# A change to a kernel

A Trainium2 kernel in raw Bass. Each change is traced through the code before it is run; then its result is given, and at the end why.

## The inputs

From the reference program:

~~~python
kernel_name = 'mk_gnn_ffn_d2_gnn_r16_b7a4e7'
~~~

The reference program's inputs, by name, type and shape:

~~~text
x: float32 [6250, 256]
src: int32 [100000]
dst: int32 [100000]
edge_attr_64: float32 [100000, 64]
L0_gnn_W_fc: float32 [256, 256]
L0_gnn_W_e: float32 [64, 256]
L0_gnn_attn_h: float32 [8, 32]
L0_gnn_attn_e: float32 [8, 32]
L0_gnn_attn_t: float32 [8, 32]
L0_gnn_bias: float32 [8, 32]
L0_ffn_sW1: float32 [256, 256]
L0_ffn_sb1: float32 [256]
L0_ffn_sW2: float32 [256, 128]
L0_ffn_sb2: float32 [128]
L0_ffn_sW3: float32 [128, 256]
L0_ffn_sb3: float32 [256]
L0_ffn_eW1: float32 [4, 256, 128]
L0_ffn_eb1: float32 [4, 128]
L0_ffn_eW2: float32 [4, 128, 64]
L0_ffn_eb2: float32 [4, 64]
L0_ffn_eW3: float32 [4, 64, 256]
L0_ffn_eb3: float32 [4, 256]
L0_ffn_gW: float32 [256, 4]
L0_ffn_gb: float32 [4]
L1_gnn_W_src: float32 [256, 256]
L1_gnn_gamma: float32 [256]
L1_gnn_beta: float32 [256]
L1_ffn_router_w: float32 [32, 256]
L1_ffn_router_b: float32 [32]
L1_ffn_W1: float32 [32, 256, 64]
L1_ffn_b1: float32 [32, 64]
L1_ffn_W2: float32 [32, 64, 256]
L1_ffn_b2: float32 [32, 256]
~~~

## The kernel

This version passes the check below. Parts that the changes do not touch are left out, as marked.

~~~python
from contextlib import ExitStack, contextmanager
import concourse.bass as bass
from concourse import mybir
fp32 = mybir.dt.float32
bf16 = mybir.dt.bfloat16
i32 = mybir.dt.int32
u32 = mybir.dt.uint32
ALU = mybir.AluOpType
ACT = mybir.ActivationFunctionType
AX = mybir.AxisListType
P = 125
N, E, D = 6250, 100000, 256
NT = N // P
ES = E // P
KD = D // 128
H0, HD = 8, 32
# ... lines 17 to 22 left out
UT = 16
EPS = 1e-5
SLOPE = 0.2
LOW = -1.0e30
# ... lines 27 to 29 left out
ds = bass.ds
def hold(eng, sem, value, pace):
    eng.wait_ge(sem, value)
    eng.sem_inc(pace, 1)
# ... lines 34 to 47 left out
def program(nc, x, src, dst, edge_attr, W_fc, W_e, attn_h, attn_e, attn_t, bias, sW1, sb1, sW2, sb2, sW3, sb3,
# ... lines 49 to 60 left out
    with ctx:
        def sb(stack, name, shape, dt=fp32):
            return stack.enter_context(nc.sbuf_tensor(name, shape, dt))
# ... lines 64 to 69 left out
        def gather_sem(name):
            return ctx.enter_context(nc.semaphore(name))
# ... lines 72 to 78 left out
                    def _(sp):
                        for one in current[-1][1]:
                            sp.sem_clear(one)
                current.pop()
        def sems(name, n):
            return [sem(f"{name}{k}") for k in range(n)]
        sem.gather = lambda name, n=1: [gather_sem(f"{name}{k}") for k in range(n)]
        pace = {e: ctx.enter_context(nc.semaphore(f"pace_{e}")) for e in ("pe", "act", "dve", "pool", "sp")}
# ... lines 87 to 89 left out
        iota = sb(ctx, "iota", [128, 128])
# ... lines 91 to 98 left out
        RELT = sb(ctx, "RELT", [P, ES])
# ... lines 100 to 102 left out
        with phase(), ExitStack() as s:
            X = sb(s, "X0", [P, NT * D])
            constants(nc, sem, ident, iota, below, ones, epsc)
            embed_nodes(nc, sb, ps, sem, sems, pace, x, W_fc, attn_h, attn_t, X, MEAN, RSTD, ident, epsc, FT, ETD)
        with phase():
            prepare_edges(nc, sb, ps, sem, sems, pace, src, dst, edge_attr, W_e, attn_e, ident, iota, below,
                          ETD, STARTD, PRED, CONTD, RANKD, DEG, RDEG, FIRSTI, RANKI, SRCT, RELT, BASEI)
        with phase(), ExitStack() as s:
            ACC = sb(s, "ACC0", [128, KD * NR])
            attend(nc, sb, ps, sem, sems, pace, FT, PRED, CONTD, ident, iota, SRCT, RELT, BASEI, ACC)
            rank_rows(nc, sb, ps, sem, sems, pace, "a", ident, None, ACC, RSUMD)
        X = sb(ctx, "X", [P, NT * D])
        with phase():
            add_attention(nc, sb, sem, sems, pace, x, RSUMD, RANKI, bias, X)
# ... lines 117 to 119 left out
        with phase(), ExitStack() as s:
            norm_stats(nc, sb, sem, "c", X, MEAN, RSTD, epsc)
            store_normed(nc, sb, sem, sems, pace, X, MEAN, RSTD, XND)
            ACC = sb(s, "ACC1", [128, KD * NR])
            sum_segments(nc, sb, ps, sem, sems, pace, "b", XND, iota, SRCT, RELT, BASEI, ACC)
# ... lines 125 to 131 left out
def constants(nc, sem, ident, iota, below, ones, epsc):
# ... lines 133 to 147 left out
def norm_stats(nc, sb, sem, tag, X, MEAN, RSTD, epsc):
    stats_done, sd_done = sem(f"stats_done_{tag}"), sem(f"sd_done_{tag}")
    with ExitStack() as s:
# ... lines 151 to 153 left out
        with nc.Block() as block:
# ... lines 155 to 167 left out
            def _(act):
                act.wait_ge(stats_done, 1)
                nc.scalar.activation(SD[:, :], MV[:, :, 1], ACT.Sqrt, bias=epsc[0:P, :]).then_inc(sd_done, 1)
def embed_nodes(nc, sb, ps, sem, sems, pace, x, W_fc, attn_h, attn_t, X, MEAN, RSTD, ident, epsc, FT, ETD):
    x_in, w_in = sem("x_in"), sem("w_in")
    with ExitStack() as s:
# ... lines 174 to 179 left out
            def _(sp):
                sp.dma_start(W[:, :, 0:D], W_fc.rearrange("(k p) n -> p k n", p=128)).then_inc(w_in, 16)
                sp.dma_start(AH[:, :], attn_h.rearrange("h d -> (h d)").partition_broadcast(128)).then_inc(w_in, 16)
                sp.dma_start(AT[:, :], attn_t.rearrange("h d -> (h d)").partition_broadcast(128)).then_inc(w_in, 16)
                xv = x.rearrange("(p i) d -> p (i d)", i=NT)
                sp.dma_start(X[0:112, :], xv[0:112, :], max_dma_last_dim=4096).then_inc(x_in, 16)
                sp.dma_start(X[112:P, :], xv[112:P, :], max_dma_last_dim=4096).then_inc(x_in, 16)
                sp.wait_ge(w_in, 48)
                sp.wait_ge(x_in, 32)
            @block.vector
            def _(dve):
                dve.wait_ge(w_in, 48)
                for n, a in enumerate((AH, AT)):
                    for k in range(KD):
                        nc.vector.tensor_tensor(TMP[:, :], W[:, k, 0:D], a[:, :], ALU.mult)
                        dve.drain()
                        nc.vector.tensor_reduce(W[:, k, D + n * H0:D + (n + 1) * H0],
                                                TMP[:, :].rearrange("p (h d) -> p h d", d=HD), AX.X, ALU.add)
                        dve.drain()
# ... lines 199 to 211 left out
        with nc.Block() as block:
            @block.vector
            def _(dve):
                with dve.Fori(0, NT // GT) as g:
                    for k in range(GT):
                        hold(dve, xn_free[k], g + 1, pace["dve"])
                        i = g * GT + k
                        nc.vector.tensor_scalar(xn[k][:, :], X[:, ds(i * D, D)], MEAN[:, ds(i, 1)],
                                                RSTD[:, ds(i, 1)], ALU.subtract, ALU.mult).then_inc(xn_ready[k], 1)
# ... lines 221 to 240 left out
            def _(act):
                for k in range(GT):
                    act.sem_inc(row_free[k], 1)
                with act.Fori(0, NT // GT) as g:
                    for k in range(GT):
                        hold(act, t_ready[k], g + 1, pace["act"])
                        nc.scalar.activation(xnT[k][:, :], pT[k][:, 0:2 * P], ACT.Copy).then_inc(xT_ready[k], 1)
                    for k in range(GT):
                        hold(act, f_ready[k], g + 1, pace["act"])
                        hold(act, stored[k], g * 32 + 32, pace["act"])
                        nc.scalar.activation(row[k][:, :], pF[k][0:P, 0:WX], ACT.Copy).then_inc(row_ready[k], 1)
# ... lines 252 to 266 left out
def prepare_edges(nc, sb, ps, sem, sems, pace, src, dst, edge_attr, W_e, attn_e, ident, iota, below,
                  ETD, STARTD, PRED, CONTD, RANKD, DEG, RDEG, FIRSTI, RANKI, SRCT, RELT, BASEI):
    C = 16
    NCH = ES // C
    with ExitStack() as s:
        V = sb(s, "V", [P, ES * H0])
# ... lines 273 to 276 left out
        with ExitStack() as t:
            QI = sb(t, "QI", [QB, ES // QB, P], i32)
            QF = sb(t, "QF", [QB, ES // QB, P])
            ebuf = [sb(t, f"ebuf{k}", [P, C * DE]) for k in range(2)]
            eT = [sb(t, f"eT{k}", [128, C // 2 * P]) for k in range(2)]
            hotA = [sb(t, f"hotA{k}", [P, C, P], bf16) for k in range(2)]
            hotB = [sb(t, f"hotB{k}", [P, C, NT], bf16) for k in range(2)]
# ... lines 284 to 291 left out
            pS = [ps(t, f"pS{k}", [128, 512]) for k in range(2)]
# ... lines 293 to 338 left out
                def _(pe):
                    pe.wait_ge(prep, 2)
                    for b in range(ES // QB):
                        if b:
                            pe.wait_ge(qc, b)
                        nc.tensor.transpose(pQ[0:P, 0:QB], QF[:, b, :], ident[0:QB, 0:QB]).then_inc(qt, 1)
            e_in, e_free = sems("attr_in", 2), sems("attr_free", 2)
            tr, cp = sems("attr_T", 2), sems("attr_Tcopied", 2)
            sc, sc_free = sems("edge_scores", 2), sems("edge_scores_free", 2)
            hot, hot_free = sems("hot", 2), sems("hot_free", 2)
            ev = edge_attr.rearrange("(p j) d -> p (j d)", j=ES)
            with nc.Block() as block:
                @block.sync
                def _(sp):
                    with sp.Fori(0, NCH // 2) as g:
                        for k in range(2):
                            hold(sp, e_free[k], g + 1, pace["sp"])
                            j = (g * 2 + k) * (C * DE)
                            sp.dma_start(ebuf[k][:, :], ev[:, ds(j, C * DE)]).then_inc(e_in[k], 16)
                @block.tensor
                def _(pe):
# ... lines 360 to 365 stand in the diff
                        for k in range(2):
                            hold(pe, e_in[k], g * 16 + 16, pace["pe"])
                            for m in range(C // 2):
# ... lines 369 to 372 left out
                            hold(pe, hot[k], g + 1, pace["pe"])
                            for m in range(C):
                                last = nc.tensor.matmul(pH[0:P, 0:NT], hotA[k][:, m, :], hotB[k][:, m, :],
                                                        start=False, stop=False, skip_group_check=True)
                            last.then_inc(hot_free[k], 1)
                            hold(pe, cp[k], g + 1, pace["pe"])
                            pe.sem_inc(e_free[k], 1)
                            hold(pe, sc_free[k], g + 1, pace["pe"])
                            for m in range(C // 2):
                                last = nc.tensor.matmul(pS[k][0:P, m * 2 * H0:(m + 1) * 2 * H0],
                                                        eT[k][:, m * P:(m + 1) * P], VB[:, :], start=True, stop=True)
                            last.then_inc(sc[k], 1)
# ... lines 385 to 387 left out
                def _(act):
# ... lines 389 to 401 stand in the diff
                            hold(dve, hot_free[k], g + 1, pace["dve"])
                            for to, a, w in ((hotA, DA, P), (hotB, DB, NT)):
                                last = nc.vector.tensor_tensor(
# ... lines 405 to 412 stand in the diff
            UN = sb(t, "UN", [P, NT])
# ... lines 414 to 437 left out
                def _(pe):
                    pe.wait_ge(tot, 1)
                    for n in range(2):
                        last = nc.tensor.matmul(pQ[0:P, n:n + 1], below[0:P, 0:P], TOT[:, n:n + 1], start=True, stop=True)
                    last.then_inc(pre, 1)
# ... lines 443 to 467 left out
        with ExitStack() as t:
# ... lines 469 to 472 left out
            OFF = sb(t, "OFF", [P, 1])
# ... lines 474 to 484 left out
            with nc.Block() as block:
                @block.gpsimd
                def _(pool):
                    pool.indirect_dma_start(C0[:, :], None, ETD[:, :],
                                            bass.IndirectOffsetOnAxis(ap=DXI[:, 1:2], axis=0)).then_inc(c0_in, 16)
                @block.sync
                def _(sp):
# ... lines 492 to 501 left out
                    sp.dma_start(PRED.rearrange("(p j) h -> p (j h)", j=ES), V[:, :]).then_inc(out_, 16)
                    sp.wait_ge(out_, 32)
                @block.tensor
                def _(pe):
                    pe.wait_ge(rtot, 1)
                    nc.tensor.matmul(pR[0][0:P, 0:1], below[0:P, 0:P], TOTR[:, :], start=True, stop=True).then_inc(rpre, 1)
                    for b in range(ES // QB):
                        pe.wait_ge(rq_done, 1)
                        if b >= 2:
                            pe.wait_ge(rtc, b - 1)
                        nc.tensor.transpose(pR[b % 2][0:P, 0:QB], RQ[:, b, :], ident[0:QB, 0:QB]).then_inc(rt, 1)
                @block.vector
                def _(dve):
                    nc.vector.tensor_tensor(CONT[:, :], DX[:, 1:ES + 1], DX[:, 0:ES], ALU.is_equal).then_inc(c_done, 1)
# ... lines 516 to 525 left out
                    nc.vector.tensor_scalar(RK[:, :], RK[:, :], OFF[:, :], None, ALU.add).then_inc(rk_done, 1)
# ... lines 527 to 531 left out
                    nc.vector.tensor_tensor(V[:, :], V[:, :], F[:, :], ALU.add).then_inc(v_done, 1)
# ... lines 533 to 539 left out
                    for b in range(ES // QB):
                        dve.wait_ge(rt, b + 1)
                        nc.vector.tensor_copy(RELT[:, b * QB:(b + 1) * QB], pR[b % 2][0:P, 0:QB]).then_inc(rtc, 1)
def attend(nc, sb, ps, sem, sems, pace, FT, PRED, CONTD, ident, iota, SRCT, RELT, BASEI, ACC):
    NCH = ES // UT
    SL = 3
    HT = UT // 2
    RW = D + H0
    with ExitStack() as s:
        G = [sb(s, f"G{k}", [P, UT, RW]) for k in range(SL)]
        idx = [sb(s, f"aidx{k}", [P, UT], i32) for k in range(SL)]
        HOT = [sb(s, f"AHOT{k}", [P, UT, P]) for k in range(SL)]
# ... lines 552 to 554 left out
        SC = sb(s, "SCT", [P, H0, UT])
# ... lines 556 to 569 left out
        R = {n: sb(s, f"R_{n}", [H0, UT]) for n in ("pw", "pc", "mn", "d0", "d1", "ta", "sb", "sn", "al", "be", "aw", "an")}
# ... lines 571 to 581 left out
        NBK = 4
# ... lines 583 to 587 left out
            def _(sp):
                cv = CONTD.rearrange("(c m j) -> m c j", m=UT, j=P)
                for h in range(H0):
                    sp.dma_start(CONTU[h * UT:(h + 1) * UT, 0:NCH * P].rearrange("m (c j) -> m c j", j=P), cv).then_inc(ld, 16)
                sp.wait_ge(ld, 16 * H0)
# ... lines 593 to 632 left out
        g_free, idx_ready, pre_free = sem("arows_free"), sem("aidx_ready"), sem("pre_free")
        e_ready, u_ready, v_ready, x_ready = sem("scores_T"), sem("scores_U"), sem("scores_less_max"), sem("scores_exp")
        pen_ready, q_ready, qs_ready = sem("pen_ready"), sem("ends_ready"), sem("ends_by_head")
        xa_ready, xe_ready, s_ready, su_ready = sem("chain_args"), sem("chain_exp"), sem("shares_ready"), sem("shares_U")
        a_ready, at_ready, att_ready = sem("attn_U"), sem("attn_T"), sem("attn_ready")
        hot, hot_free, w_ready = sem("ahot"), sem("ahot_free"), sem("aweighted")
        fc_ready, val_ready = sems("firsts_ready", 2), sems("firsts_done", 2)
        prod, pfree = sems("aprod", NBK), sems("abank_free", NBK)
# ... lines 641 to 645 left out
        with nc.Block() as block:
            @block.gpsimd
            def _(pool):
                def gather(c, k, i, more=True):
                    hold(pool, g_free, c * WG + 1, pace["pool"])
                    nc.gpsimd.tensor_copy(idx[k][:, :], SRCT[:, ds(c * UT, UT)]).then_inc(idx_ready, 1)
# ... lines 652 to 660 left out
            def _(sp):
                pv = PRED.rearrange("(t p) h -> p t h", p=P)
                def load(c, k, i, more=True):
                    hold(sp, pre_free, c + 1, pace["sp"])
                    sp.dma_start(PRE[k][:, :, :], pv[:, ds(c * UT, UT), :]).then_inc(pre_in[k], 16)
                sp.sem_inc(pre_free, SL)
                rotate(sp, NCH, SL, lambda c, k, i: None, load)
            @block.scalar
            def _(act):
                regs = [[act.alloc_register(f"abase{h}_{m}") for m in range(HT)] for h in range(2)]
                acc = ACC[:, :].rearrange("p (c r) -> p c r", c=KD)
                def penalties(c):
                    nc.scalar.activation(CT[:, :], CONTU[:, ds(c * P, P + 1)], ACT.Copy)
                    nc.scalar.activation(PEN[:, :], CONTU[:, ds(c * P, P + 1)], ACT.Identity, bias=LOWC[:, :],
                                         scale=-LOW).then_inc(pen_ready, 1)
                def exponentials(c):
                    hold(act, v_ready, c + 1, pace["act"])
                    nc.scalar.activation(U["ex"][:, :], U["m"][:, :], ACT.Exp).then_inc(x_ready, 1)
                def chain(c):
                    hold(act, xa_ready, c + 1, pace["act"])
                    nc.scalar.activation(XA[:, :, :], XA[:, :, :], ACT.Exp).then_inc(xe_ready, 1)
                def attention(c):
                    hold(act, at_ready, c + 1, pace["act"])
                    nc.scalar.activation(ATT[:, :, :], pV[0:P, 0:128].rearrange("p (h m) -> p h m", m=UT),
                                         ACT.Copy).then_inc(att_ready, 1)
                def first(c, k, i):
                    act.sem_inc(fc_ready[1], 1)
                    for step in (penalties, exponentials, chain, attention):
                        step(c)
                def finish(h, n):
                    hold(act, val_ready[h], n, pace["act"])
                    for j in range(HT):
                        r = act.snap(regs[h][j], min_val=0, max_val=N - 1)
                        nc.scalar.activation(acc[:, :, ds(r, 1)], VAL[h][:, :, j:j + 1], ACT.Copy)
                def rest(c, k, i, more):
                    steps = {0: penalties, 3: exponentials, 9: chain}
                    for h in range(2):
                        act.load(regs[h], BASEI[0:1, ds(c * UT + h * HT, HT)])
                        for j in range(HT):
# ... lines 700 to 703 left out
                            hold(act, prod[b], c * CPB + m // NBK + 1, pace["act"])
# ... lines 705 to 707 left out
                            nc.scalar.activation(LC[h][:, :, j:j + 1], acc[:, :, ds(r, 1)], ACT.Copy)
                            nc.scalar.activation(FC[h][:, :, j:j + 1], sums[:, :, 0:1], ACT.Copy)
                            nc.scalar.activation(acc[:, :, ds(r + 1, P - 1)], sums[:, :, 1:P], ACT.Copy).then_inc(pfree[b], 1)
                        hold(act, pfree[NBK - 1], c * CPB + (h + 1) * (CPB // 2) + 1, pace["act"])
                        act.sem_inc(fc_ready[h], 1)
# ... lines 713 to 722 left out
            def _(pe):
                pe.sem_inc(g_free, SL * WG)
                pe.sem_inc(hot_free, SL)
                for b in range(NBK):
                    pe.sem_inc(pfree[b], 1)
# ... lines 728 to 731 left out
                def ends(c):
                    hold(pe, q_ready, c + 1, pace["pe"])
                    nc.tensor.matmul(pQ[0:H0, 0:6 * UT], HSEL[:, :], Q[:, :, :].rearrange("p q m -> p (q m)"),
                                     start=True, stop=True).then_inc(qs_ready, 1)
                def shares(c):
# ... lines 737 to 742 left out
                    last.then_inc(su_ready, 1)
# ... lines 744 to 749 left out
                def rest(c, k, i, more):
                    steps = {0: scores, 5: ends}
                    hold(pe, hot, c * 2 + 2, pace["pe"])
                    for m in range(UT):
# ... lines 754 to 758 left out
                        hold(pe, pfree[b], c * CPB + m // NBK + 1, pace["pe"])
                        for f in range(KD):
                            last = nc.tensor.matmul(pA[b][:, f * P:(f + 1) * P], G[k][:, m, f * 128:(f + 1) * 128],
                                                    HOT[k][:, m, :], start=True, stop=True)
                        last.then_inc(prod[b], 1)
                        if m % WB == WB - 1:
                            hold(pe, prod[b], c * CPB + m // NBK + 1, pace["pe"])
                            pe.sem_inc(g_free, 1)
                    pe.sem_inc(hot_free, 1)
# ... lines 768 to 772 left out
            def _(dve):
                def scores(c, k, i):
# ... lines 775 to 778 left out
                    dve.sem_inc(pre_free, 1)
                    nc.vector.scalar_tensor_tensor(SC[:, :, :], SC[:, :, :], SLOPE, SC[:, :, :], ALU.mult,
# ... lines 781 to 794 stand in the diff
                    dve.drain()
                    nc.vector.tensor_tensor(U["m"][:, :], U["f"][:, :], U["b"][:, :], ALU.max)
                    dve.drain()
# ... lines 798 to 804 stand in the diff
                    dve.drain()
                    for n, v in ((MQ, U["f"][:, P - 1:P]), (SQ, U["fs"][:, P - 1:P]), (FQ, U["b"][:, 0:1]),
# ... lines 807 to 811 left out
                    dve.drain()
                    nc.vector.tensor_tensor(U["m"][:, :], U["m"][:, :], U["bs"][:, :], ALU.add)
# ... lines 814 to 820 stand in the diff
                    nc.vector.tensor_scalar(R["pc"][:, :], QS[:, CQ, :], 1.0, -LOW, ALU.subtract, ALU.mult)
                    nc.vector.tensor_copy(WP[:, 1:UT + 1], QS[:, WQ, :])
# ... lines 823 to 831 left out
                    nc.vector.tensor_tensor(XA[:, 1, :], QS[:, FQ, :], R["mn"][:, :], ALU.subtract)
                    dve.drain()
# ... lines 834 to 840 stand in the diff
                    dve.drain()
                    nc.vector.tensor_tensor_scan(TR[:, 1:UT + 1], R["d0"][:, :], R["d1"][:, :], TR[:, 0:1], ALU.mult, ALU.add)
# ... lines 843 to 853 left out
                    nc.vector.tensor_tensor(R["aw"][:, :], R["al"][:, :], WP[:, 0:UT], ALU.mult)
                    dve.drain()
# ... lines 856 to 862 stand in the diff
                    dve.drain()
                    nc.vector.scalar_tensor_tensor(U["rest"][:, :], U["first"][:, :], BU1[:, 0:1], U["rest"][:, :],
                                                   ALU.mult, ALU.add)
                    dve.drain()
                    nc.vector.tensor_tensor(U["a"][:, :], U["a"][:, :], U["rest"][:, :], ALU.mult).then_inc(a_ready, 1)
                    nc.vector.tensor_copy(AL[k][:, :, :, :],
# ... lines 869 to 882 stand in the diff
                    dve.drain()
# ... lines 884 to 920 left out
def sum_segments(nc, sb, ps, sem, sems, pace, tag, TABLE, iota, SRCT, RELT, BASEI, ACC):
    K = 8
# ... lines 923 to 940 stand in the diff
                            pool.indirect_dma_start(G[k][m][:, :], None, TABLE[:, :],
                                                    bass.IndirectOffsetOnAxis(ap=idx[k][:, m:m + 1], axis=0)
# ... lines 943 to 982 stand in the diff
                            dve.drain()
def rank_rows(nc, sb, ps, sem, sems, pace, tag, ident, weight, ACC, RSUMD):
    K = 5
    with ExitStack() as s:
# ... lines 987 to 993 left out
        with nc.Block() as block:
            @block.scalar
            def _(act):
                v = ACC[:, :].rearrange("p (c r) -> p c r", c=KD)
                for k in range(K):
                    act.sem_inc(t_ready[k], 1)
                with act.Fori(0, NT // K) as g:
                    for k in range(K):
                        hold(act, t_ready[k], g + 1, pace["act"])
                        nc.scalar.activation(col[k][:, :].rearrange("p (c r) -> p c r", c=KD),
                                             v[:, :, ds((g * K + k) * P, P)], ACT.Copy).then_inc(c_ready[k], 1)
            @block.tensor
            def _(pe):
                if weight is not None:
                    pe.wait_ge(w_in, 16)
                with pe.Fori(0, NT // K) as g:
# ... lines 1010 to 1021 left out
            def _(dve):
                for k in range(K):
                    dve.sem_inc(r_ready[k], 1)
                with dve.Fori(0, NT // K) as g:
                    for k in range(K):
                        hold(dve, t_ready[k], g + 2, pace["dve"])
                        hold(dve, r_out[k], g * 16 + 16, pace["dve"])
                        nc.vector.tensor_copy(row[k][:, :], pT[k][0:P, 0:D]).then_inc(r_ready[k], 1)
            @block.sync
            def _(sp):
# ... lines 1032 to 1035 left out
                with sp.Fori(0, NT // K) as g:
# ... lines 1037 to 1041 left out
def add_attention(nc, sb, sem, sems, pace, x, RSUMD, RANKI, bias, X):
    K = 5
    b_in = sem("bias_in")
    with ExitStack() as s:
# ... lines 1046 to 1048 left out
        y_in, y_free, idx_ready = sem.gather("y_in", 2), sems("y_free", 2), sems("yidx_ready", 2)
        with nc.Block() as block:
            @block.sync
            def _(sp):
                xv = x.rearrange("(p i) d -> p (i d)", i=NT)
                sp.dma_start(X[0:112, :], xv[0:112, :], max_dma_last_dim=4096).then_inc(b_in, 16)
                sp.dma_start(X[112:P, :], xv[112:P, :], max_dma_last_dim=4096).then_inc(b_in, 16)
                sp.dma_start(BI[:, :], bias.rearrange("h d -> (h d)").partition_broadcast(P)).then_inc(b_in, 16)
                sp.wait_ge(b_in, 48)
            @block.gpsimd
            def _(pool):
                with pool.Fori(0, NT // (2 * K)) as g:
                    for k in range(2):
                        hold(pool, y_free[k], g + 1, pace["pool"])
                        nc.gpsimd.memset(Y[k][:, :], 0.0).then_inc(idx_ready[k], 1)
                        nc.gpsimd.tensor_copy(idx[k][:, :], RANKI[:, ds((g * 2 + k) * K, K)]).then_inc(idx_ready[k], 1)
                        hold(pool, idx_ready[k], g * 2 + 2, pace["pool"])
# ... lines 1066 to 1070 left out
            def _(dve):
# ... lines 1072 to 1074 left out
                with dve.Fori(0, NT // (2 * K)) as g:
# ... lines 1076 to 1092 left out
            def _(dve):
                with dve.Fori(0, NT // 2) as g:
                    for k in range(2):
                        hold(dve, n_out[k], g * 16 + 16, pace["dve"])
                        i = g * 2 + k
                        nc.vector.tensor_scalar(row[k][:, :], X[:, ds(i * D, D)], MEAN[:, ds(i, 1)],
                                                RSTD[:, ds(i, 1)], ALU.subtract, ALU.mult).then_inc(n_ready[k], 1)
            @block.sync
            def _(sp):
                for k in range(2):
                    sp.sem_inc(n_out[k], 16)
                with sp.Fori(0, NT // 2) as g:
                    for k in range(2):
                        hold(sp, n_ready[k], g + 1, pace["sp"])
                        sp.dma_start(xv[:, ds(g * 2 + k, 1), :].rearrange("p o d -> p (o d)"),
                                     row[k][:, :]).then_inc(n_out[k], 16)
                for k in range(2):
                    sp.wait_ge(n_out[k], 16 * (NT // 2 + 1))
def gated_experts(nc, sb, ps, sem, sems, pace, sW1, sb1, sW2, sb2, sW3, sb3, eW1, eb1, eW2, eb2, eW3, eb3, gW, gb,
                  X, MEAN, RSTD, ident, ones):
    NB = NG * EH2 // 128
    with ExitStack() as s:
# ... lines 1115 to 1145 left out
        xn_ready, t_ready, x_ready = sem("fxn_ready"), sem("fxT_psum"), sem("fxT_ready")
# ... lines 1147 to 1182 left out
            def _(pool):
                nc.gpsimd.memset(E2[:, :, :], 0.0).then_inc(w_set, 1)
                nc.gpsimd.memset(SEL[:, :, :], 1.0).then_inc(w_pad, 1)
                pool.wait_ge(w_pad, 1)
                nc.gpsimd.affine_select(out=SEL[:, :, :], in_=SEL[:, :, :], compare_op=ALU.is_ge, fill=0.0, base=0,
                                        pattern=[[128, NB], [1, 128]], channel_multiplier=-EH2).then_inc(w_pad, 1)
                pool.wait_ge(w_pad, 2)
                nc.gpsimd.affine_select(out=SEL[:, :, :], in_=SEL[:, :, :], compare_op=ALU.is_ge, fill=0.0, base=EH2 - 1,
                                        pattern=[[-128, NB], [-1, 128]], channel_multiplier=EH2)
        NGR = NT // GT
        with nc.Block() as block:
# ... lines 1194 to 1266 left out
            def _(act):
                def normed(g, k):
                    hold(act, t_ready, g + 1, pace["act"])
                    nc.scalar.activation(xT[k][:, :, :].rearrange("p c (k q) -> p k c q", q=P),
                                         pT[:, 0:GT * KD * P].rearrange("p (k c q) -> p k c q", c=KD, q=P),
                                         ACT.Copy).then_inc(x_ready, 1)
# ... lines 1273 to 1373 left out
def mean_layer(nc, sb, ps, sem, sems, pace, RSUMD, RANKI, RDEG, gamma, beta, X, MEAN, RSTD, ident, epsc):
    K = 5
    with ExitStack() as s:
# ... lines 1377 to 1381 left out
        SC = sb(s, "SC", [128, KD])
        SH = sb(s, "SH", [128, KD])
# ... lines 1384 to 1389 left out
        w_in, y_in, y_free, idx_ready = sem("bn_w_in"), sem.gather("my_in", 2), sems("my_free", 2), sems("midx_ready", 2)
        x_ready, z_ready, t_ready, b_read = (sems("mxn_ready", K), sems("mz_ready", K), sems("mz_T", K),
# ... lines 1392 to 1394 left out
            def _(sp):
                sp.dma_start(GA[:, :], gamma.rearrange("(k p) -> p k", p=128), allow_slow_non_contiguous=True).then_inc(w_in, 16)
                sp.dma_start(BE[:, :], beta.rearrange("(k p) -> p k", p=128), allow_slow_non_contiguous=True).then_inc(w_in, 16)
                sp.wait_ge(w_in, 32)
# ... lines 1399 to 1433 left out
            def _(act):
                with act.Fori(0, NT // K) as g:
                    for m in range(K):
                        hold(act, t_ready[m], g + 1, pace["act"])
                        nc.scalar.activation(Z[:, :, ds((g * K + m) * P, P)],
                                             pT[m][:, 0:2 * P].rearrange("p (c q) -> p c q", c=KD), ACT.Copy).then_inc(b_read[m], 1)
# ... lines 1440 to 1468 left out
            def _(act):
                act.wait_ge(agg, 1)
                nc.scalar.activation(SC[:, :], SH[:, :], ACT.Sqrt, bias=epsc[:, :]).then_inc(sq, 1)
        zr_ready, zt_ready, zx_done = sems("zr_ready", K), sems("zT_psum", K), sems("z_added", K)
        with nc.Block() as block:
            @block.scalar
            def _(act):
                for m in range(K):
                    act.sem_inc(zt_ready[m], 1)
                with act.Fori(0, NT // K) as g:
                    for m in range(K):
                        hold(act, zt_ready[m], g + 1, pace["act"])
                        for c in range(KD):
                            last = nc.scalar.activation(zr[m][:, c, :], Z[:, c, ds((g * K + m) * P, P)], ACT.Relu,
                                                        bias=SH[:, c:c + 1], scale=SC[:, c:c + 1])
# ... lines 1484 to 1496 left out
            def _(dve):
                with dve.Fori(0, NT // K) as g:
                    for m in range(K):
                        hold(dve, zt_ready[m], g + 2, pace["dve"])
                        v = X[:, ds((g * K + m) * D, D)]
                        nc.vector.tensor_tensor(v, v, pT[m][0:P, 0:D], ALU.add).then_inc(zx_done[m], 1)
def top_experts(nc, sb, ps, sem, sems, pace, router_w, router_b, W1, b1, W2, b2, X, MEAN, RSTD, ident, iota, ones, out):
    with ExitStack() as s:
# ... lines 1505 to 1529 left out
        xn_ready, t_ready, x_ready, l_ready, oh_ready, ot_ready, ot_copied = (
# ... lines 1531 to 1554 left out
            def _(pool):
                nc.gpsimd.memset(OFFM[:, :, :], LOW).then_inc(o_set, 1)
                pool.wait_ge(o_set, 1)
                nc.gpsimd.affine_select(out=OFFM[:, :, :], in_=OFFM[:, :, :], compare_op=ALU.not_equal, fill=0.0, base=0,
                                        pattern=[[-1, NE], [0, EH]], channel_multiplier=1)
            @block.tensor
            def _(pe):
                pe.wait_ge(w_in, 16 * 13)
                for c in range(KD):
                    last = nc.tensor.transpose(pT[:, c * NE:(c + 1) * NE], RWN[:, c * 128:(c + 1) * 128], ident[0:NE, 0:NE])
                last.then_inc(rt, 1)
            @block.vector
            def _(dve):
                dve.wait_ge(rt, 1)
                nc.vector.tensor_copy(RW[:, :, :], pT[:, 0:KD * NE].rearrange("p (c e) -> p c e", e=NE))
        with nc.Block() as block:
# ... lines 1571 to 1603 left out
            def _(act):
# ... lines 1605 to 1609 left out
                def rest(g, k, more):
                    for b in range(HB):
# ... lines 1612 to 1614 left out
                        nc.scalar.activation(hid[:, b, :], pH[b % 4][:, 0:GC], ACT.Relu,
                                             bias=MB1[:, b:b + 1]).then_inc(h_read[b % 4], 1)
# ... lines 1617 to 1708 left out
~~~

## The check

Each version is built for the chip and then run in the instruction-level simulator with its race detector on. The run must end, and the outputs must be finite and agree with the reference within bounds. A version can fail by a data race, a semaphore race, a deadlock, NaN or inf, wrong values, a read of memory that it has not written, or a refusal by the build. The simulator fills memory that was never written with NaN and refuses most reads of bytes that still belong to an earlier tile.

## Change 1, to the kernel above

~~~diff
--- before.py
+++ after.py
@@ -360,6 +360,7 @@
                     for k in range(2):
                         pe.sem_inc(e_free[k], 1)
                         pe.sem_inc(hot_free[k], 1)
+                        pe.sem_inc(sc_free[k], 1)
                     nc.tensor.matmul(pH[0:P, 0:NT], ZB[0:P, 0:P], ZB[0:P, 0:NT], start=True, stop=False,
                                      skip_group_check=True)
                     with pe.Fori(0, NCH // 2) as g:
@@ -389,13 +390,13 @@
                     with act.Fori(0, NCH // 2) as g:
                         for k in range(2):
                             hold(act, tr[k], g + 1, pace["act"])
-                            hold(act, sc_free[k], g + 1, pace["act"])
                             nc.scalar.activation(eT[k][:, 0:4 * P], pE[k][:, 0:4 * P], ACT.Copy)
                             nc.scalar.activation(eT[k][:, 4 * P:8 * P], pX[k][:, 0:4 * P], ACT.Copy).then_inc(cp[k], 1)
+                            hold(act, sc[k], g + 1, pace["act"])
+                            nc.scalar.activation(V[:, ds((g * 2 + k) * (C * H0), C * H0)], pS[k][0:P, 0:C * H0],
+                                                 ACT.Copy).then_inc(sc_free[k], 1)
                 @block.vector
                 def _(dve):
-                    for k in range(2):
-                        dve.sem_inc(sc_free[k], 1)
                     with dve.Fori(0, NCH // 2) as g:
                         for k in range(2):
                             j = (g * 2 + k) * C
@@ -405,8 +406,6 @@
                                     to[k][:, :, :], iota[0:P, 0:w].unsqueeze(1).to_broadcast([P, C, w]),
                                     a[:, ds(j, C)].unsqueeze(2).to_broadcast([P, C, w]), ALU.is_equal)
                             last.then_inc(hot[k], 1)
-                            hold(dve, sc[k], g + 1, pace["dve"])
-                            nc.vector.tensor_copy(V[:, ds(j * H0, C * H0)], pS[k][0:P, 0:C * H0]).then_inc(sc_free[k], 1)
             tot, pre = sem("node_totals"), sem("node_prefix")
             INC = sb(t, "INC", [P, 2, NT])
             NEQ = sb(t, "NEQ", [P, NT])
@@ -781,14 +780,14 @@
                                                    ALU.max).then_inc(e_ready, 1)
                 def onehots(c, k, h):
                     if h == 0:
-                        hold(dve, hot_free, c + 1, pace["dve"])
+                        dve.wait_ge(hot_free, c + 1)
                     nc.vector.tensor_tensor(HOT[k][:, h * HT:(h + 1) * HT, :],
                                             iota[0:P, 0:P].unsqueeze(1).to_broadcast([P, HT, P]),
                                             RELT[:, ds(c * UT + h * HT, HT)].unsqueeze(2).to_broadcast([P, HT, P]),
                                             ALU.is_equal).then_inc(hot, 1)
                 def maxima(c):
                     hold(dve, u_ready, c + 1, pace["dve"])
-                    hold(dve, pen_ready, c + 1, pace["dve"])
+                    dve.wait_ge(pen_ready, c + 1)
                     nc.vector.tensor_tensor_scan(U["f"][:, :], PEN[:, 0:P], pU[:, 0:P], LOW, ALU.add, ALU.max)
                     nc.vector.tensor_tensor_scan(U["b"][:, ::-1], PEN[:, 1:P + 1][:, ::-1], pU[:, 0:P][:, ::-1], LOW,
                                                  ALU.add, ALU.max)
@@ -798,7 +797,7 @@
                     nc.vector.tensor_tensor(U["m"][:, :], pU[:, 0:P], U["m"][:, :], ALU.subtract).then_inc(v_ready, 1)
                     nc.vector.tensor_tensor_scan(U["first"][:, :], CT[:, 0:P], CT[:, 0:P], 1.0, ALU.mult, ALU.min)
                 def sums(c):
-                    hold(dve, x_ready, c + 1, pace["dve"])
+                    dve.wait_ge(x_ready, c + 1)
                     nc.vector.tensor_tensor_scan(U["fs"][:, :], CT[:, 0:P], U["ex"][:, :], 0.0, ALU.mult, ALU.add)
                     nc.vector.tensor_tensor_scan(U["bs"][:, ::-1], CT[:, 1:P + 1][:, ::-1], U["ex"][:, ::-1], 0.0,
                                                  ALU.mult, ALU.add)
@@ -814,7 +813,7 @@
                     dve.drain()
                     nc.vector.reciprocal(U["m"][:, :], U["m"][:, :])
                 def joint_maxima(c):
-                    hold(dve, qs_ready, c + 1, pace["dve"])
+                    dve.wait_ge(qs_ready, c + 1)
                     nc.vector.tensor_copy(QS[:, :, :], pQ[0:H0, 0:6 * UT].rearrange("p (q m) -> p q m", m=UT))
                     dve.drain()
                     nc.vector.tensor_scalar(R["pw"][:, :], QS[:, WQ, :], 1.0, -LOW, ALU.subtract, ALU.mult)
@@ -834,7 +833,7 @@
                     nc.vector.tensor_tensor(XA[:, 2, :], XA[:, 1, :], QS[:, WQ, :], ALU.mult).then_inc(xa_ready, 1)
                     nc.vector.tensor_tensor(U["a"][:, :], U["ex"][:, :], U["m"][:, :], ALU.mult)
                 def joint_shares(c):
-                    hold(dve, xe_ready, c + 1, pace["dve"])
+                    dve.wait_ge(xe_ready, c + 1)
                     nc.vector.tensor_tensor(R["d0"][:, :], XA[:, 0, :], QS[:, WQ, :], ALU.mult)
                     nc.vector.tensor_tensor(R["d1"][:, :], XA[:, 2, :], QS[:, SQ, :], ALU.mult)
                     nc.vector.tensor_tensor(R["sb"][:, :], XA[:, 1, :], QS[:, GQ, :], ALU.mult)
@@ -856,7 +855,7 @@
                     nc.vector.tensor_tensor(R["an"][:, :], R["al"][:, :], R["aw"][:, :], ALU.subtract).then_inc(s_ready, 1)
                     nc.vector.tensor_copy(WP[:, 0:1], WP[:, UT:UT + 1])
                 def attention(c, k):
-                    hold(dve, su_ready, c + 1, pace["dve"])
+                    dve.wait_ge(su_ready, c + 1)
                     nc.vector.tensor_tensor(BU[:, :], pQ[:, 128:128 + UT], MSEL[:, :], ALU.mult)
                     dve.drain()
                     nc.vector.tensor_reduce(BU1[:, :], BU[:, :], AX.X, ALU.add)
@@ -869,14 +868,14 @@
                                           pQ[:, 160:160 + 2 * KD * UT].rearrange("p (n f m) -> p n f m", f=KD, m=UT))
                 def weight(c, k, n):
                     if n == 0:
-                        hold(dve, att_ready, c + 1, pace["dve"])
+                        dve.wait_ge(att_ready, c + 1)
                     m = n * WB
                     v = G[k][:, m:m + WB, 0:D].rearrange("p m (h d) -> p m h d", d=HD)
                     nc.vector.tensor_tensor(v, v, ATT[:, :, m:m + WB].rearrange("p h m -> p m h").unsqueeze(3)
                                             .to_broadcast([P, WB, H0, HD]), ALU.mult).then_inc(w_ready, 1)
                 def firsts(n, k, h):
                     a = slice(h * HT, (h + 1) * HT)
-                    hold(dve, fc_ready[h], n, pace["dve"])
+                    dve.wait_ge(fc_ready[h], n)
                     nc.vector.tensor_tensor(FT1[h][:, :, :], LC[h][:, :, :], AL[k][:, 1, :, a], ALU.mult)
                     dve.drain()
                     nc.vector.tensor_tensor(FT1[h][:, :, :], FT1[h][:, :, :], FC[h][:, :, :], ALU.add)
@@ -923,18 +922,20 @@
     with ExitStack() as s:
         G = [[sb(s, f"G{tag}{k}_{m}", [P, D]) for m in range(K)] for k in range(2)]
         HOT = [sb(s, f"HOT{tag}{k}", [P, K, P]) for k in range(2)]
+        OFF = [sb(s, f"OFF{tag}{k}", [P, K, P]) for k in range(2)]
+        NREL = [sb(s, f"NREL{tag}{k}", [P, K]) for k in range(2)]
         idx = [sb(s, f"idx{tag}{k}", [P, K], i32) for k in range(2)]
         pA = [ps(s, f"pA{tag}{m}", [128, 512]) for m in range(K)]
         g_in = [sem.gather(f"rows_in_{tag}{k}", K) for k in range(2)]
-        g_free, idx_ready = sems(f"rows_free_{tag}", 2), sems(f"idx_ready_{tag}", 2)
+        idx_ready = sems(f"idx_ready_{tag}", 2)
         hot, prod = sems(f"onehot_{tag}", 2), sems(f"prod_{tag}", K)
-        hot_free, pfree = sems(f"onehot_free_{tag}", 2), sems(f"sum_bank_free_{tag}", K)
+        pfree = sems(f"sum_bank_free_{tag}", K)
         with nc.Block() as block:
             @block.gpsimd
             def _(pool):
                 with pool.Fori(0, ES // (2 * K)) as g:
                     for k in range(2):
-                        hold(pool, g_free[k], g + 1, pace["pool"])
+                        hold(pool, prod[K - 1], g * 2 + k + 1, pace["pool"])
                         nc.gpsimd.tensor_copy(idx[k][:, :], SRCT[:, ds((g * 2 + k) * K, K)]).then_inc(idx_ready[k], 1)
                         hold(pool, idx_ready[k], g + 1, pace["pool"])
                         for m in range(K):
@@ -943,40 +944,44 @@
                                                     ).then_inc(g_in[k][m], 16)
             @block.tensor
             def _(pe):
-                for k in range(2):
-                    pe.sem_inc(hot_free[k], 1)
-                    pe.sem_inc(g_free[k], 1)
+                pe.sem_inc(prod[K - 1], 2)
                 with pe.Fori(0, ES // (2 * K)) as g:
                     for k in range(2):
                         hold(pe, hot[k], g + 1, pace["pe"])
                         for m in range(K):
                             hold(pe, g_in[k][m], g * 16 + 16, pace["pe"])
-                            hold(pe, pfree[m], g * 2 + k + 1, pace["pe"])
+                            pe.wait_ge(pfree[m], g * 2 + k + 1)
                             for c in range(KD):
                                 last = nc.tensor.matmul(pA[m][:, c * P:(c + 1) * P], G[k][m][:, c * 128:(c + 1) * 128],
                                                         HOT[k][:, m, :], start=True, stop=True)
                             last.then_inc(prod[m], 1)
-                        hold(pe, prod[K - 1], g * 2 + k + 1, pace["pe"])
-                        pe.sem_inc(hot_free[k], 1)
-                        pe.sem_inc(g_free[k], 1)
+            @block.scalar
+            def _(act):
+                with act.Fori(0, ES // (2 * K)) as g:
+                    for k in range(2):
+                        nc.scalar.activation(NREL[k][:, :], RELT[:, ds((g * 2 + k) * K, K)], ACT.Copy, scale=-1.0)
+                        act.drain()
+                        for m in range(K):
+                            nc.scalar.activation(OFF[k][:, m, :], iota[0:P, 0:P], ACT.Abs, bias=NREL[k][:, m:m + 1])
+                        act.drain()
+                        act.wait_ge(prod[K - 1], g * 2 + k + 1)
+                        nc.scalar.activation(HOT[k][:, :, :], OFF[k][:, :, :], ACT.Relu, bias=1.0,
+                                             scale=-1.0).then_inc(hot[k], 1)
             @block.vector
             def _(dve):
                 for m in range(K):
                     dve.sem_inc(pfree[m], 1)
                 nc.vector.memset(ACC[:, :], 0.0)
+                dve.drain()
                 regs = [dve.alloc_register(f"base_{tag}{m}") for m in range(K)]
                 acc = ACC[:, :].rearrange("p (c r) -> p c r", c=KD)
                 with dve.Fori(0, ES // (2 * K)) as g:
                     for k in range(2):
                         t = (g * 2 + k) * K
-                        hold(dve, hot_free[k], g + 1, pace["dve"])
-                        nc.vector.tensor_tensor(HOT[k][:, :, :], iota[0:P, 0:P].unsqueeze(1).to_broadcast([P, K, P]),
-                                                RELT[:, ds(t, K)].unsqueeze(2).to_broadcast([P, K, P]),
-                                                ALU.is_equal).then_inc(hot[k], 1)
                         dve.load(regs, BASEI[0:1, ds(t, K)])
                         for m in range(K):
-                            hold(dve, prod[m], g * 2 + k + 1, pace["dve"])
                             r = dve.snap(regs[m], min_val=0, max_val=N - 1)
+                            dve.wait_ge(prod[m], g * 2 + k + (3 if m == K - 1 else 1))
                             nc.vector.tensor_tensor(acc[:, :, ds(r, P)], acc[:, :, ds(r, P)],
                                                     pA[m][:, 0:2 * P].rearrange("p (c r) -> p c r", c=KD),
                                                     ALU.add).then_inc(pfree[m], 1)
~~~

### Trace

1. The hunks, in order.
 - PE preamble of `prepare_edges`: one added `pe.sem_inc(sc_free[k], 1)` for each of two k.
 - ACT there: the `sc_free` wait goes; a wait on `sc[k]` and a copy of `pS[k]` to `V` come in. DVE loses its `sc_free` seed, its `sc` wait and its `V` copy.
 - `attend`: nine DVE `hold` calls become `dve.wait_ge`, on `hot_free`, `pen_ready`, `x_ready`, `qs_ready`, `xe_ready`, `su_ready`, `att_ready` and `fc_ready` among others, with the same values.
 - `sum_segments`: new SBUF `OFF`, `NREL`; `g_free` and `hot_free` go; `prod[7]` starts at 2; HOT is built on ACT; DVE waits change; a drain follows the memset of ACC.

2. `sc_free` first. PE waits `hold(pe, sc_free[k], g + 1, ...)`. Trip g=0 needs 1, and PE's own seed, earlier in its program, gives it. Trip 1 needs 2, given by ACT's copy of trip 0; trip 24 (NCH//2 = 25) needs 25, the seed plus 24 copies. Could ACT's increment meet the wait that the seed should meet? ACT waits for `sc[k] >= 1`, which follows that PE wait. The counts are distinct.

3. Does removing the ACT wait on `sc_free` expose `eT[k]`? PE reads `eT[k]` in the score matmuls that end in `last.then_inc(sc[k], 1)`. ACT rewrites `eT[k]` in trip g only after its own `hold(act, sc[k], g, ...)` in trip g-1, so those reads have ended. In trip 0 there is no earlier reader. That line closes it.

4. `pS[k]` and `V`. Copied columns start at (g*2+k)*128 with width 128; at g=24, k=1 they are 6272 to 6399, and V has 800*8 = 6400. `pS[k]` is filled by 8 matmuls of 16 columns, 128 in all. ACT may read PSUM and write SBUF. PE's next write of that bank follows `sc_free`. DVE no longer touches it, so no bank has two engines at once there. `V` is next used in later blocks; the copies are in order on ACT, and passing blocks likewise hand over results at the block end, as `RW` does with no semaphore.

5. Is there a cycle in that block? PE for k: transposes, `hot[k]`, `cp[k]`, `sc_free[k]`, scores. ACT for k: `tr[k]`, two copies that raise `cp[k]`, then `sc[k]`. At k=0, trip 0: `tr` 1, `cp` 1, scores, `sc` 1, copy, `sc_free` 2. PE's k=1 transposes need none of ACT's later work. DVE needs only `hot_free`, raised by PE before `cp`. No circle; the transposes' own lines 369 to 372 are left out but unchanged.

6. `attend`: what did `hold` give beyond the wait? `eng.wait_ge(sem, value)` then `eng.sem_inc(pace, 1)`. No printed line waits on `pace`. Values and positions are the same. The instruction after each wait is the first consumer: for example `sums` waits for `x_ready` and its first scan reads `U["ex"]`; the second scan is later in the same queue, which the Trainium skill (PSUM page) calls strict FIFO for VectorE. A sequencer increment is no completion fence on that page, so none of the DVE read-after-write safety lay in the removed `sem_inc`. `U["m"]` and `U["f"]` still have their drains. Closed.

7. `prod[7]` in `sum_segments`. Let t = 2g+k, 0 to 99. After the seed and iteration t's last matmul it is t+3. The pool waits for t+1 before refilling idx[k] and G[k]: at t=0 and t=1 the seed of 2 is enough; at t=2 it needs 3, iteration 0 complete; at t=99 it needs 100, iteration 97 complete. That is the last user of slot k. PE finishes matmuls in program order, so banks 0 to 6 are done as well.

8. DVE waits. For m below 7, `prod[m] >= t+1`: iteration t's own matmul. For m=7, t+3: 3 at t=0, 52 at t=49, 102 at t=99, each the own matmul. PE waits for `pfree[m] >= t+1`: the seed at t=0, then the addition of t-1, so a bank is neither overwritten while read nor read early. The extra increments by PE's sequencer and matmuls are in one engine's order, and no two of them can satisfy a wait meant for another.

9. `g_in[k][m]` could mix two gathers? PE waits for g*16+16, and the next gather on that semaphore is issued after `prod[7]` shows that iteration's matmuls complete, hence after PE's wait. Closed. Likewise `hot[k]`: its next increment follows that `prod[7]` count.

10. The new ACT chain. `NREL[k]` = -RELT in eight columns, drain; `OFF[k][:, m, :]` = |iota + NREL[:, m]|, drain; then after `prod[7] >= t+1`, HOT[k] = relu(1 - OFF). Writers come before readers under those names, with drains between. HOT[k] reuse at t=2 waits for 3, iteration 0's last read. The OFF[k] rewrite at t=2 follows Relu of t=0 with drains between. Values: distance 0 gives 1, distance 1 gives 0, distance 2 or more gives a negative and then 0. RELT was compared for equality with whole-number iota and feeds one-hots, so the distances are whole numbers; the result equals `is_equal`.

11. Operands: `bias=1.0`, `scale=-1.0` are immediates, the [P,1] `NREL` column is a pointer bias. The Trainium skill's ScalarE page allows both immediate and per-partition forms, and says relu, copy and abs sit in every table set. Whether the builder has a constant for a bias of 1.0 is not printed; the code makes its own buffers only for EPS and LOW biases.

12. ACC. Before, the memset was ordered to the adds through `hot`, PE and `prod`. `hot` now comes from ACT, so that chain is gone; the added `dve.drain()` stands between memset and first add. Each add keeps the drain after it. `snap` before the wait reads only registers filled by `dve.load`.

13. Space grows by 2*4000 + 2*32 = 8064 bytes per partition. X is 51200, G 16384, HOT 8000, ACC near 51000, the rest small; well under the limit.

14. Weighing: every count, slot and drain matches. The riskiest new access is the ACT rewrite of HOT[k], closed by `act.wait_ge(prod[K - 1], g * 2 + k + 1)` with the seed of 2. The residual doubt is builder acceptance of the activation immediates. The forecast is a pass.

Verdict before the run: it passes the check (chance of passing: 82 in 100).

### Result

The version passed the check.

## Why change 1 passed

A near version failed with a data race:

~~~text
RaceCondition: Single-core race (core 0)
READ(ACC1) without proper synchronization with prior op WRITE(ACC1) which is DVE instruction #4803, but this READ is only synchronized with DVE instructions through #4802.
Prior Instruction I-7174 : DVE Memset out=[dt.float32@ACC1_set:[[12750, 128], [1, 12750]]] mode=Const constant=0 
Current Instruction I-7195 : DVE TensorTensor out=[dt.float32@ACC1_set:R[DVE_tmp_7198][[12750, 128], [6375, 2], [1, 125]]] in=[dt.float32@ACC1_set:R[DVE_tmp_7198][[12750, 128], [6375, 2], [1, 125]], dt.float32@pAb0_set:[[512, 128], [1, 250]]] op=AluOpType.add  update:S[sum_bank_free_b0]++1
~~~

From that version to this one (the hunks that bear on the fault; 14 others are left out):

~~~diff
--- before.py
+++ after.py
@@ -978,4 +973,5 @@
                     dve.sem_inc(pfree[m], 1)
                 nc.vector.memset(ACC[:, :], 0.0)
+                dve.drain()
                 regs = [dve.alloc_register(f"base_{tag}{m}") for m in range(K)]
                 acc = ACC[:, :].rearrange("p (c r) -> p c r", c=KD)
~~~

The easiest place to break is `nc.vector.memset(ACC[:, :], 0.0)` followed by the first add, which reads and writes `acc`. Both run on DVE. In the kernel before the change they were ordered indirectly: DVE built HOT after the memset and raised `hot[k]`, PE waited for it, the matmuls raised `prod[m]`, and DVE waited for `prod[m]` before adding. HOT is now built on ACT, so `hot[k]` and `prod[m]` say nothing about the memset. The new `dve.drain()` directly after the memset takes over.

The near version had no drain there. Where it built HOT is not printed, but its message shows that no chain such as the earlier one through `hot` ordered the memset before the add. Its message names the pair: Memset I-7174 as the prior write of `ACC1`, DVE instruction #4803, and TensorTensor I-7195, synchronized only through #4802, one short. The one differing line that is printed, the drain, closes this pair.

The deciding rule is in the message and in the skill: the VectorE page says that a same-engine read-after-write without a semaphore is not made safe by the automatic pipeline flush, and the PSUM page says that an explicit drain waits for the engine to go fully idle.

Elsewhere the seed of 2 on `prod[K - 1]` matches the waits: t+1 for slot reuse by pool and ACT, t+3 for DVE's read of the last bank.

On a chip. No chip run of this version is shown, and a pass in the simulator leaves that open.

The trace in hindsight. The forecast was right. Step 12 decided it: it saw that the chain through `hot` was gone and that `dve.drain()` replaces it. Step 14 nevertheless named the HOT rewrite as the riskiest access, while the near run broke at ACC. One false count, in step 1: "nine DVE `hold` calls become `dve.wait_ge`". The diff changes eight: `hot_free`, `pen_ready`, `x_ready`, `qs_ready`, `xe_ready`, `su_ready`, `att_ready`, `fc_ready`. The other recounted numbers hold. Step 5 rests partly on left-out transposes, and step 11 left open whether the builder takes `bias=1.0`; the pass settles that it does.

To carry over. When the producer of a semaphore moves from one engine to another, list what the old engine had queued before its increment, such as a memset, and check that its later readers on that engine still have a wait or a drain.
